# A change to a kernel

A Trainium2 kernel in Tile. Each change is traced through the code before it is run; then its result is given, and at the end why.

## The reference

~~~python
import numpy as np
import jax
import jax.numpy as jnp
def _softmax(x, axis=-1):
    return jax.nn.softmax(x, axis=axis)
def _gelu(x):
    return jax.nn.gelu(x, approximate=True)
def _silu(x):
    return jax.nn.silu(x)
def _sigmoid(x):
    return jax.nn.sigmoid(x)
def _layernorm(x, axis=-1, eps=1e-05):
    m = jnp.mean(x, axis=axis, keepdims=True)
    v = jnp.var(x, axis=axis, keepdims=True)
    return (x - m) / jnp.sqrt(v + eps)
def _scatter_add(tgt, idx, src, axis=0):
    return tgt.at[idx].add(src)
def _segment_sum(src, seg, n):
    return jax.ops.segment_sum(src, seg, n)
kernel_name = 'mk_macaron_d1_jaxref_r8_2f255a'
def setup_inputs(seed: int=0):
    np.random.seed(seed)
    _w = jnp.asarray
    def _L0_attn_setup():
        import jax, jax.numpy as jnp
        import numpy as np
        D_INNER = 256
        D_STATE = 16
        key = jax.random.key(seed)
        k1, k2 = jax.random.split(key)
        B, L = (4, 256)
        x = jax.random.normal(k1, (B, L, D_INNER), dtype=jnp.float32)
        A_init = jnp.arange(1, D_STATE + 1, dtype=jnp.float32)
        A_log = jnp.log(jnp.broadcast_to(A_init[None, :], (D_INNER, D_STATE)))
        D = jnp.ones((D_INNER,), dtype=jnp.float32)
        fan_in = D_INNER
        bound = 1.0 / np.sqrt(fan_in)
        W_xproj = jax.random.uniform(k2, (D_INNER + 2 * D_STATE, D_INNER), minval=-bound, maxval=bound, dtype=jnp.float32)
        return {'x': x, 'A_log': A_log, 'D': D, 'W_xproj': W_xproj}
    _L0_attn_in = _L0_attn_setup()
    def _L0_ffn_setup():
        import jax, jax.numpy as jnp
        import numpy as np
        E, TOPK, H, I, NSH = (8, 2, 256, 640, 2)
        B, S = (2, 128)
        key = jax.random.key(seed)
        ks = jax.random.split(key, 8)
        sc = 0.02
        return {'x': jax.random.normal(ks[0], (B, S, H), dtype=jnp.float32), 'w_router': jax.random.normal(ks[1], (E, H), dtype=jnp.float32), 'wg': jax.random.normal(ks[2], (E, I, H), dtype=jnp.float32) * sc, 'wu': jax.random.normal(ks[3], (E, I, H), dtype=jnp.float32) * sc, 'wd': jax.random.normal(ks[4], (E, H, I), dtype=jnp.float32) * sc, 'sg': jax.random.normal(ks[5], (NSH, I, H), dtype=jnp.float32) * sc, 'su': jax.random.normal(ks[6], (NSH, I, H), dtype=jnp.float32) * sc, 'sd': jax.random.normal(ks[7], (NSH, H, I), dtype=jnp.float32) * sc}
    _L0_ffn_in = _L0_ffn_setup()
    _d = {'L0_attn_x': _L0_attn_in['x'], 'L0_attn_A_log': _L0_attn_in['A_log'], 'L0_attn_D': _L0_attn_in['D'], 'L0_attn_W_xproj': _L0_attn_in['W_xproj'], 'L0_ffn_w_router': _L0_ffn_in['w_router'], 'L0_ffn_wg': _L0_ffn_in['wg'], 'L0_ffn_wu': _L0_ffn_in['wu'], 'L0_ffn_wd': _L0_ffn_in['wd'], 'L0_ffn_sg': _L0_ffn_in['sg'], 'L0_ffn_su': _L0_ffn_in['su'], 'L0_ffn_sd': _L0_ffn_in['sd']}
    _x0 = _d['L0_attn_x']
    _d['L0_attn_x'] = jax.random.normal(jax.random.fold_in(jax.random.key(seed), 1), (4, 256, 256), dtype=_x0.dtype)
    del _x0
    return _d
def reference(L0_attn_x, L0_attn_A_log, L0_attn_D, L0_attn_W_xproj, L0_ffn_w_router, L0_ffn_wg, L0_ffn_wu, L0_ffn_wd, L0_ffn_sg, L0_ffn_su, L0_ffn_sd):
    def _L0_attn_ref(x, A_log, D, W_xproj):
        import jax, jax.numpy as jnp
        import numpy as np
        D_INNER = 256
        D_STATE = 16
        Bsz, L, Dm = x.shape
        N = A_log.shape[1]
        x_proj = jnp.einsum('bld,ed->ble', x, W_xproj)
        dt = jax.nn.softplus(x_proj[..., :Dm])
        B_ssm = x_proj[..., Dm:Dm + N]
        C_ssm = x_proj[..., Dm + N:]
        A = -jnp.exp(A_log)
        def step(h, inp):
            x_t, dt_t, B_t, C_t = inp
            A_bar = jnp.exp(dt_t[..., None] * A)
            B_bar = dt_t[..., None] * B_t[:, None, :]
            h = A_bar * h + B_bar * x_t[..., None]
            y_t = jnp.einsum('bdn,bn->bd', h, C_t) + D * x_t
            return (h, y_t)
        xs = (jnp.swapaxes(x, 0, 1), jnp.swapaxes(dt, 0, 1), jnp.swapaxes(B_ssm, 0, 1), jnp.swapaxes(C_ssm, 0, 1))
        h0 = jnp.zeros((Bsz, Dm, N), dtype=x.dtype)
        _, ys = jax.lax.scan(step, h0, xs)
        return jnp.swapaxes(ys, 0, 1)
    def _L0_ffn_ref(x, w_router, wg, wu, wd, sg, su, sd):
        import jax, jax.numpy as jnp
        import numpy as np
        E, TOPK, H, I, NSH = (8, 2, 256, 640, 2)
        B, S = (2, 128)
        b, s, h = x.shape
        xt = x.reshape(-1, h)
        T = xt.shape[0]
        logits = jnp.einsum('th,eh->te', xt.astype(jnp.float32), w_router.astype(jnp.float32))
        scores = jax.nn.sigmoid(logits)
        topk_w, topk_i = jax.lax.top_k(scores, TOPK)
        topk_w = topk_w / jnp.sum(topk_w, axis=-1, keepdims=True)
        comb = jnp.zeros((T, E), dtype=xt.dtype)
        comb = comb.at[jnp.arange(T)[:, None], topk_i].add(topk_w.astype(xt.dtype))
        gate = jax.nn.silu(jnp.einsum('th,eih->tei', xt, wg))
        up = jnp.einsum('th,eih->tei', xt, wu)
        expert_out = jnp.einsum('tei,ehi->teh', gate * up, wd)
        out = jnp.einsum('te,teh->th', comb, expert_out)
        sgate = jax.nn.silu(jnp.einsum('th,jih->tji', xt, sg))
        sup = jnp.einsum('th,jih->tji', xt, su)
        out = out + jnp.einsum('tji,jhi->th', sgate * sup, sd)
        return out.reshape(b, s, h)
    x = L0_attn_x
    x = x + 0.5 * _L0_ffn_ref(_layernorm(x, axis=-1), L0_ffn_w_router, L0_ffn_wg, L0_ffn_wu, L0_ffn_wd, L0_ffn_sg, L0_ffn_su, L0_ffn_sd)
    x = x + _L0_attn_ref(_layernorm(x, axis=-1), L0_attn_A_log, L0_attn_D, L0_attn_W_xproj)
    x = x + 0.5 * _L0_ffn_ref(_layernorm(x, axis=-1), L0_ffn_w_router, L0_ffn_wg, L0_ffn_wu, L0_ffn_wd, L0_ffn_sg, L0_ffn_su, L0_ffn_sd)
    return x
_drawn_inputs = setup_inputs
def setup_inputs(seed=0):
    import zlib
    import numpy as np
    out = dict(_drawn_inputs(seed))
    spreads = {'L0_attn_D': (1.0, 0.2)}
    factors = {'L0_ffn_w_router': 4.585, 'L0_ffn_wg': 3.966, 'L0_ffn_wu': 3.882, 'L0_ffn_wd': 3.939}
    for name, (base, spread) in spreads.items():
        noise = np.random.default_rng([zlib.crc32(name.encode()), seed]).standard_normal(out[name].shape)
        drawn = base * np.exp(spread * noise) if base else spread * noise
        out[name] = jnp.asarray(drawn.astype(out[name].dtype))
    for name, factor in factors.items():
        out[name] = (out[name] * factor).astype(out[name].dtype)
    return out
~~~

## The kernel

This version passes the check below. Parts that the changes do not touch are left out, as marked.

~~~python
from contextlib import ExitStack, contextmanager
import concourse.bass as bass
import concourse.tile as tile
from concourse import mybir
from concourse.masks import make_identity
from concourse._compat import with_exitstack
F32 = mybir.dt.float32
F16 = mybir.dt.float16
I32 = mybir.dt.int32
AF = mybir.ActivationFunctionType
ALU = mybir.AluOpType
AX = mybir.AxisListType
PSUM = bass.MemoryType.PSUM
DRAM = bass.MemoryType.DRAM
P = 128
T = 1024
H = 256
E = 8
NSH = 2
I = 640
NI = I // P
G2 = 2 * I
NB = 4
NT = T // P
NS = 16
NMORE = (2 * T) // P - 1
NBLK = E + NMORE
ROW = 2 * H
SX = 2.0 ** 11
SW = 2.0 ** 8
SH = 2.0 ** 4
SGU = 1.0 / (SX * SW)
SHU = SH * SGU
SY = 0.5 / (SH * SW)
LMIN = -87.25
DPRE = 5
PLO = ()
LNACT = ()
BIG = 1.5 * P * 2.0 ** 23
S1N = 3
FIRST = (11, 4)
WIN = (40, 17, 17)
AHEAD = 4
FRONT = 2
LAG = 2
RGU = 5
YB = 1
MIX = (10, 10)
DS = 3, (3, 4)
DW = 1, (2, 2)
SB = (2, 3, 1, 1)
HB = 3
BB = 3
NAB = 2
NUSUAL = 12
ALIAS = {"kv": "r_gt", "hotb": "r_eq", "bs": "r_pr", "mp": "r_gt", "nbk": "r_gt"}
CHUNKS = ((0, 256), (512, 256), (1024, 128))
PASSES = ((0, 0), (0, 1), (1, 0))
def _drain(g):
    for _ in g:
        pass
def _interleave(*gens):
    live = [[g, n, 0] for g, n in gens]
    while live:
        best = min(live, key=lambda s: s[2] / s[1])
        try:
            next(best[0])
            best[2] += 1
        except StopIteration:
            live.remove(best)
@with_exitstack
def kernel_body(ctx: ExitStack, tc: tile.TileContext, x, wgu, wd, wr, wx, alog, dvec, out):
    nc = tc.nc
    pool = lambda name, bufs, **kw: ctx.enter_context(tc.tile_pool(name=name, bufs=bufs, **kw))
# ... lines 75 to 77 left out
    sm = pool("small", 2)
    dp = pool("dram", 1, space=DRAM)
    w_s = wp.tile([P, NSH, 3, 2, G2], F16, name="w_s")
    w_r = wp.tile([P, E, 3, 2, G2], F16, name="w_r")
    xa = cp.tile([P, NT, H], F32, name="xa")
    x_t = x.rearrange("b (t p) h -> p (b t) h", p=P)
    out_r = out.rearrange("b l h -> (b l) h")
    def region(i):
        return w_s[:, i] if i < NSH else w_r[:, i - NSH]
    LAST = NSH + E - 1
    def load_expert(i, last):
        e = E + i if i < NSH else i - NSH
        srcs = wgu[e, :, 0], wgu[e, :, 1], wd[e].rearrange("p c h -> p (c h)")
        view = lambda j, n: region(j)[:, n].rearrange("p a c -> p (a c)").bitcast(F32)
        raws = [view(i + 1, n) for n in range(3)] if i < LAST else [view(i, 1), view(i, 2), last]
        for n in range(3) if i < LAST else (2, 0, 1):
            nc.sync.dma_start(raws[n], srcs[n])
            yield
        raws_of[i] = raws
    raws_of = {}
    def split_expert(i):
        for n, raw in enumerate(raws_of[i]):
            hi, lo = region(i)[:, n, 0], region(i)[:, n, 1]
            if (i, n) in PLO:
                nc.scalar.activation(raw, raw, AF.Copy, scale=SW)
# ... lines 103 to 111 left out
    wr_sb = cp.tile([P, 2, E], F32, name="wr_sb")
# ... lines 113 to 116 left out
    a_neg = cp.tile([P, 2, NS], F32, name="a_neg")
    nc.sync.dma_start(a_neg, alog)
    id32 = cp.tile([P, P], F32, name="id32")
    make_identity(nc, id32)
    id16 = cp.tile([P, P], F16, name="id16")
    nc.vector.tensor_copy(id16, id32)
    mhalf = cp.tile([P, 2], F32, name="mhalf")
    nc.vector.memset(mhalf, -0.5)
    ones16 = cp.tile([P, P], F16, name="ones16")
    nc.vector.memset(ones16, 1.0)
    tri16 = cp.tile([P, P], F16, name="tri16")
# ... lines 128 to 130 left out
    low = cp.tile([P, E, E], F16, name="low")
# ... lines 132 to 134 left out
    def iota(shape, pattern, base, mult, name):
        t = cp.tile(shape, F32, name=name)
        nc.gpsimd.iota(t, pattern, base=base, channel_multiplier=mult, allow_small_or_imprecise_dtypes=True)
        return t
# ... lines 139 to 142 left out
    row = cp.tile([P, P], F16, name="row")
    nc.gpsimd.iota(row, [[-1, P]], base=0, channel_multiplier=0, allow_small_or_imprecise_dtypes=True)
    chain = cp.tile([P, E * NT], F16, name="chain")
    nc.vector.memset(chain, 1.0)
    nc.vector.memset(chain.rearrange("p (e t) -> p e t", t=NT)[:, :, 0:1], 0.0)
    ones8 = cp.tile([P, E], F32, name="ones8")
    nc.vector.memset(ones8, 1.0)
    vals = cp.tile([P, 2, NT, E], F32, name="vals")
    xs = [dp.tile([T, ROW], F16, name=f"xs{f}") for f in range(2)]
    acc = [dp.tile([T + P, H], F32, name=f"acc{f}") for f in range(2)]
    bc_d = [dp.tile([2 * NS, 256], F32, name=f"bc_d{b}") for b in range(NB)]
    def layernorm(b, tg, scale=1.0):
        xn = sm.tile([P, 2, H], F32, tag="xn", name=f"xn_{tg}{b}", bufs=1)
        st = sm.tile([P, 2, 6], F32, tag="lnst", name=f"lnst_{tg}{b}")
        mv = sm.tile([P, 2, 2], F32, tag="lnmv", name=f"lnmv_{tg}{b}")
        rs = sm.tile([P, 2], F32, tag="lnrs", name=f"lnrs_{tg}{b}")
# ... lines 159 to 163 left out
        if tg in LNACT:
            nb = sm.tile([P, 2], F32, tag="lnnb", name=f"lnnb_{tg}{b}")
# ... lines 166 to 174 left out
    def transpose32(bank, xn, tg, b):
        pt = bank(f"pt32_{tg}{b}")
        for k in range(2):
            for i in range(2):
                nc.tensor.transpose(pt[:, k * 256 + i * P:k * 256 + (i + 1) * P],
                                    xn[:, i, k * P:(k + 1) * P], id32)
        xnT = sm.tile([P, 2, 256], F32, tag="xnT", name=f"xnT_{tg}{b}")
        nc.scalar.activation(xnT.rearrange("p k l -> p (k l)"), pt, AF.Copy)
        return xnT
    def split_tokens(rows, xn):
        for i in range(2):
            nc.scalar.activation(rows[:, i, 0:H], xn[:, i], AF.Copy)
            nc.gpsimd.tensor_tensor(rows[:, i, H:2 * H], xn[:, i], rows[:, i, 0:H], ALU.subtract)
    def shared_xT(bank, rows, tg, b):
        pt = bank(f"pt16_{tg}{b}", F16, 1024)
        for hl in range(2):
            for k in range(2):
                for i in range(2):
                    o = (hl * 2 + k) * 256 + i * P
                    c = hl * H + k * P
                    nc.tensor.transpose(pt[:, o:o + P], rows[:, i, c:c + P], id16)
        xT = xtp.tile([P, 2, 2, 256], F16, tag="xT", name=f"xT_{tg}{b}")
        nc.scalar.activation(xT.rearrange("p a k l -> p (a k l)"), pt, AF.Copy)
        return xT
    def logits(lg, o, xnT):
        for i in range(2):
            for k in range(2):
                nc.tensor.matmul(lg[:, o + i * E:o + (i + 1) * E], xnT[:, k, i * P:(i + 1) * P], wr_sb[:, k],
                                 start=k == 0, stop=k == 1)
    def routing(rp, f):
        new = lambda shape, s, dt: rp.tile(shape, dt, tag=f"q_{s}", name=f"{s}{f}", bufs=1)
        q = {"cum": new([P, NT, E] if f else [P, E * NT], "cum", F16), "sel": new([P, 2, NT, E], "sel", F16),
             "kk": new([P, 2, NT], "kk", F32), "val": new([P, 2, NT, 3], "val", F16),
             "nrf": new([P, 2, NT], "nrf", F16), "first": new([P, 2, NT], "first", F16)}
        if f:
            nc.vector.memset(q["cum"][:, NT - 1], 0.0)
            q["last"] = q["cum"][:, NT - 1]
        else:
            q["last"] = q["cum"].rearrange("p (e t) -> p e t", t=NT)[:, :, NT - 1]
            q["head"] = q["cum"].rearrange("p (e t) -> p e t", t=NT)[:, :, 1]
        nc.vector.tensor_copy(q["val"][:, :, :, 0], tok1)
        return q
    def route(rp, bank, lg, q, f, t0, nt):
        nm = lambda s: f"{s}_{f}_{t0}"
        tmp = lambda shape, s, dt=F32: rp.tile(shape, dt, tag=f"r_{s}", name=nm(s), bufs=1)
        N = nt * E
# ... lines 221 to 224 left out
        nc.scalar.activation(ex, ex, AF.Exp, scale=-1.0 / SX)
# ... lines 226 to 288 left out
    def finalize(rp, bank, q, f):
        nm = lambda s: f"{s}_{f}"
        new = lambda shape, s, dt=F32: sm.tile(shape, dt, tag=f"z_{s}", name=nm(s), bufs=1)
        tmp = lambda shape, s, dt=F32: rp.tile(shape, dt, tag=ALIAS.get(s, f"z_{s}"), name=nm(s), bufs=1)
# ... lines 293 to 295 left out
            nc.tensor.matmul(cnt[:, E:2 * E], ones16, q["head"], start=True, stop=True)
        hots = []
        for a in range(2):
            hot = rp.tile([P, NT, P], F16, tag="hh", name=nm(f"hot{a}"), bufs=HB)
# ... lines 300 to 310 left out
        nb = tmp([P, E], "nb")
        nc.vector.tensor_reduce(nb, nbk, AX.X, ALU.add)
        end = tmp([P, E], "end")
        nc.vector.tensor_tensor_scan(end, ones8, nb, 0.0, ALU.mult, ALU.add)
        nc.vector.tensor_tensor(nb, end, nb, ALU.subtract)
        bs = tmp([P, 2 * NT, E], "bs")
        nc.vector.tensor_tensor(bs, q["sel"].rearrange("p a t e -> p (a t) e"),
                                nb[:, None].to_broadcast([P, 2 * NT, E]), ALU.mult)
        bk = tmp([P, 2 * NT], "bk")
        nc.vector.tensor_reduce(bk, bs, AX.X, ALU.add)
        nc.vector.scalar_tensor_tensor(bk, bk, float(P), q["kk"].rearrange("p a t -> p (a t)"), ALU.mult, ALU.add)
        full = [P, 2 * NT, NMORE]
        nc.vector.tensor_tensor(hot[:, :, E:], bk.unsqueeze(2).to_broadcast(full),
                                jblk[:, None].to_broadcast(full), ALU.is_equal)
        full = [P, 2 * NT, 3, NBLK]
        kv = tmp(full, "kv", F16)
        nc.vector.tensor_tensor(kv, hot[:, :, None].to_broadcast(full),
                                q["val"].rearrange("p a t c -> p (a t) c").unsqueeze(3).to_broadcast(full),
                                ALU.mult)
        pm = bank(nm("pm"))
        for i in range(2 * NT):
            nc.tensor.matmul(pm[:, :3 * NBLK], hots[i // NT][:, i % NT],
                             kv[:, i].rearrange("p c j -> p (c j)"), start=i == 0, stop=i == 2 * NT - 1)
        le = tmp([1, NMORE, E], "le")
        full = [1, NMORE, E]
        nc.vector.scalar_tensor_tensor(le, end[0:1, None, :].to_broadcast(full), float(P),
                                       jblk[0:1, :, None].to_broadcast(full), ALU.mult, ALU.is_lt)
        bef = tmp([1, NMORE], "bef")
        nc.vector.tensor_reduce(bef, le, AX.X, ALU.add)
        be = new([1, NMORE], "be", I32)
        nc.vector.tensor_scalar(be, bef, float(E - 1), None, ALU.min)
        mp = tmp([P, 3, NBLK], "mp")
        nc.vector.tensor_copy(mp.rearrange("p c j -> p (c j)"), pm[:, :3 * NBLK])
        src = new([P, NBLK], "src", I32)
        nc.vector.tensor_scalar(src, mp[:, 0], -1.0, 0.0, ALU.add, ALU.max)
        wt = new([P, NBLK], "wt")
        nc.vector.tensor_tensor(wt, mp[:, 1], mp[:, 2], ALU.add)
        nc.vector.tensor_scalar(wt, wt, SY / SX, None, ALU.mult)
        pad = tmp([P, NBLK], "pad")
        nc.vector.tensor_scalar(pad, mp[:, 0], 0.5, dump, ALU.is_lt, ALU.mult)
        dst = new([P, NBLK], "dst", I32)
        nc.vector.tensor_tensor(dst, pad, src, ALU.add)
        used = new([1, 1], "used", I32)
        if f == 0:
            over = tmp([1, 1], "over")
            nc.vector.tensor_reduce(over, cnt[0:1, E:2 * E], AX.X, ALU.max)
            nc.vector.tensor_scalar(over, over, P + 0.5, float(2 * NBLK), ALU.is_gt, ALU.mult)
            nc.vector.tensor_tensor(used, over, end[0:1, E - 1:E], ALU.add)
        else:
            nc.vector.tensor_copy(used, end[0:1, E - 1:E])
        return be, src, dst, wt, used
    def expert(e):
        return e if isinstance(e, int) else bass.ds(e, 1)
    def block_load(rp, bank, plan, f, j):
        xb = rp.tile([P, ROW], F16, tag="xb", name=f"xb_{f}{j}", bufs=4)
        nc.gpsimd.indirect_dma_start(xb, None, xs[f][:, :], bass.IndirectOffsetOnAxis(plan[1][:, j:j + 1], 0))
        return xb
    def block_front(rp, plan, f, j, xb):
        xbT = rp.tile([P, 4, P], F16, tag="xbT", name=f"xbT_{f}{j}", bufs=3)
        nc.sync.dma_start_transpose(xbT, xb)
        return xbT
    def block_up(rp, bank, f, j, ev, xbT, hs, c):
        c0, w = CHUNKS[c]
        gu = bank("gu", f"gu_{f}{j}{c}")
        n = 0
        for k in range(2):
            for xi, wi in PASSES:
                nc.tensor.matmul(gu[:, :2 * w], xbT[:, xi * 2 + k],
                                 w_r[:, expert(ev), k, wi, c0:c0 + 2 * w],
                                 start=n == 0, stop=n == 5)
                n += 1
        sg = rp.tile([P, 256], F32, tag="sg", name=f"sg_{f}{j}{c}")
        nc.scalar.activation(sg[:, :w], gu[:, :w], AF.Silu, scale=SGU)
        nc.vector.scalar_tensor_tensor(sg[:, :w], gu[:, w:2 * w], SHU, sg[:, :w], ALU.mult, ALU.mult)
        hi, lo = (hs[:, q * I + c0 // 2:q * I + c0 // 2 + w] for q in range(2))
        nc.scalar.activation(hi, sg[:, :w], AF.Copy)
        nc.vector.tensor_tensor(lo, sg[:, :w], hi, ALU.subtract)
    def block_turn(rp, f, j, hs):
        hT = rp.tile([P, 2 * NI, P], F16, tag="hT", name=f"hT_{f}{j}", bufs=3)
        nc.sync.dma_start_transpose(hT, hs)
        return hT
    def block_down(rp, bank, plan, f, j, ev, hT):
        py = bank("y", f"py_{f}{j}")
        for c in range(NI):
            nc.tensor.matmul(py, hT[:, c], w_r[:, expert(ev), 2, :, c * H:(c + 1) * H],
                             start=c == 0, stop=False)
            nc.tensor.matmul(py[:, :H], hT[:, NI + c], w_r[:, expert(ev), 2, 0, c * H:(c + 1) * H],
                             start=False, stop=c == NI - 1)
        yo = rp.tile([P, H], F32, tag="yo", name=f"yo_{f}{j}")
        nc.scalar.activation(yo, py[:, :H], AF.Copy, scale=plan[3][:, j:j + 1])
        nc.vector.scalar_tensor_tensor(yo, py[:, H:], plan[3][:, j:j + 1], yo, ALU.mult, ALU.add)
        nc.gpsimd.indirect_dma_start(acc[f][:, :], bass.IndirectOffsetOnAxis(plan[2][:, j:j + 1], 0), yo, None,
                                     compute_op=ALU.add)
    def preload(plan, f):
        x2 = sm.tile([P, FRONT, ROW], F16, tag="xn", name=f"xb_{f}", bufs=1)
        t2 = sm.tile([P, FRONT, 4, P], F16, tag="xnT", name=f"xbT_{f}")
        for j in range(FRONT):
            nc.gpsimd.indirect_dma_start(x2[:, j], None, xs[f][:, :],
                                         bass.IndirectOffsetOnAxis(plan[1][:, j:j + 1], 0))
            nc.sync.dma_start_transpose(t2[:, j], x2[:, j])
        return {j: t2[:, j] for j in range(FRONT)}
    def run_blocks(rp, bank, plan, f, j0, j1, pre):
        xb = {j: block_load(rp, bank, plan, f, j) for j in range(j0 + len(pre), min(j0 + AHEAD, j1))}
        xbT = dict(pre) or {j: block_front(rp, plan, f, j, xb.pop(j)) for j in range(j0, min(j0 + FRONT, j1))}
        ev, hT = {}, {}
        for j in range(j0, j1 + LAG):
            if j < j1:
                ev[j] = j
                if j >= E:
                    ev[j] = nc.tensor.value_load(plan[0][0:1, j - E:j - E + 1], min_val=0, max_val=E - 1)
                hs = rp.tile([P, 2 * I], F16, tag="hs", name=f"hs_{f}{j}")
                for c in range(3):
                    block_up(rp, bank, f, j, ev[j], xbT[j], hs, c)
                hT[j] = block_turn(rp, f, j, hs)
            if j + FRONT < j1:
                xbT[j + FRONT] = block_front(rp, plan, f, j + FRONT, xb.pop(j + FRONT))
            if j + AHEAD < j1:
                xb[j + AHEAD] = block_load(rp, bank, plan, f, j + AHEAD)
            if j - LAG >= j0:
                block_down(rp, bank, plan, f, j - LAG, ev.pop(j - LAG), hT.pop(j - LAG))
            yield
    @contextmanager
    def block_pools(name, gu, y):
        with tc.tile_pool(name=f"rps{name}", bufs=1, space=PSUM) as rps, \
                tc.tile_pool(name=f"routed{name}", bufs=2) as rp:
            nbuf = {"gu": gu, "y": y}
            yield rp, lambda tag, name, dt=F32, w=512: rps.tile([P, w], dt, tag=tag, name=name, bufs=nbuf[tag])
    def rare(plan, f):
        used = nc.values_load(plan[4][0:1, 0:1], min_val=NMORE + 1 - E, max_val=NMORE + 2 * NBLK)
        with tc.If(used > NUSUAL):
            with block_pools(f"_{f}", 6, 2) as (rp, bank):
                _drain(run_blocks(rp, bank, plan, f, E, NBLK, {}))
            nc.vector.tensor_copy(plan[2][:, E:], dump.to_broadcast([P, NMORE]))
    def shared_ffn(sh, gub, yb, xT, f, b, tanh, depth, bufs):
        def up(s, c):
            gu = gub(f"sgu_{f}{b}{s}{c}")
            blk = min(c // 2, 2)
            w = CHUNKS[blk][1]
            go = CHUNKS[blk][0] + (c - 2 * blk) * P
            for q, o in enumerate((go, go + w)):
                n = 0
                for k in range(2):
                    for xi, wi in PASSES:
                        nc.tensor.matmul(gu[:, q * 256:(q + 1) * 256], w_s[:, s, k, wi, o:o + P],
                                         xT[:, xi, k], start=n == 0, stop=n == 5)
                        n += 1
            th = sh.tile([P, 256], F32, tag="sth", name=f"sth_{f}{b}{s}{c}", bufs=bufs[0])
            if tanh:
                nc.scalar.activation(th, gu[:, :256], AF.Tanh, scale=0.5 * SGU)
                nc.vector.scalar_tensor_tensor(th, th, 1.0, gu[:, :256], ALU.add, ALU.mult)
                nc.vector.scalar_tensor_tensor(th, th, 0.5 * SGU * SHU, gu[:, 256:], ALU.mult, ALU.mult)
            else:
                nc.scalar.activation(th, gu[:, :256], AF.Silu, scale=SGU)
                nc.vector.scalar_tensor_tensor(th, gu[:, 256:], SHU, th, ALU.mult, ALU.mult)
            hT = sh.tile([P, 2, 256], F16, tag="shT", name=f"shT_{f}{b}{s}{c}", bufs=bufs[1])
            nc.scalar.activation(hT[:, 0], th, AF.Copy)
            nc.gpsimd.tensor_tensor(hT[:, 1], th, hT[:, 0], ALU.subtract)
            return hT
        py = yb(f"spy_{f}{b}")
        def down(s, c, hT):
            for i in range(2):
                for n, (hi, wi) in enumerate(PASSES):
                    nc.tensor.matmul(py[:, i * H:(i + 1) * H], hT[:, hi, i * P:(i + 1) * P],
                                     w_s[:, s, 2, wi, c * H:(c + 1) * H],
                                     start=s == 0 and c == 0 and i == 0 and n == 0,
                                     stop=s == NSH - 1 and c == NI - 1 and n == 2, skip_group_check=True)
        pend = []
        for s in range(NSH):
            for c in range(NI):
                pend.append((s, c, up(s, c)))
                if len(pend) > depth:
                    down(*pend.pop(0))
# ... lines 483 to 485 left out
        xv = xa[:, 2 * b:2 * b + 2].rearrange("p t h -> p (t h)")
        nc.vector.scalar_tensor_tensor(xv, py, SY, xv, ALU.mult, ALU.add)
        yield
    def ssm_pre(ap, bank, dtxb, b):
        xn = layernorm(b, "s")
        xnT = transpose32(bank, xn, "s", b)
        yield
        pb = bank(f"pb_{b}")
        for k in range(2):
            nc.tensor.matmul(pb[:2 * NS, :256], wx_sb[:, k, H:], xnT[:, k], start=k == 0, stop=k == 1)
        bc = ap.tile([2 * NS, 256], F32, tag="bc", name=f"bc_{b}", bufs=1)
        nc.vector.tensor_copy(bc, pb[:2 * NS, :256])
        nc.sync.dma_start(bc_d[b], bc)
        yield
        pd = bank(f"pd_{b}")
        for m in range(2):
            for k in range(2):
                nc.tensor.matmul(pd[:, m * 256:(m + 1) * 256], wx_sb[:, k, m * P:(m + 1) * P], xnT[:, k],
                                 start=k == 0, stop=k == 1)
        dt = ap.tile([P, 2, 256], F32, tag="dt", name=f"dt_{b}")
        dtf = dt.rearrange("p m l -> p (m l)")
        nc.scalar.activation(dtf, pd, AF.Abs)
        nc.scalar.activation(dtf, dtf, AF.Exp, scale=-1.0)
        nc.scalar.activation(dtf, dtf, AF.Ln, bias=1.0)
        nc.vector.scalar_tensor_tensor(dtf, pd, 0.0, dtf, ALU.max, ALU.add)
        yield
        dtx = dtxb(f"dtx_{b}")
        nc.vector.tensor_tensor(dtx, dtf, xnT.rearrange("p m l -> p (m l)"), ALU.mult)
        return dt, dtx, xnT
    def ssm_slices(ap, abb, py, b, dt, dtx, xnT):
        def head(n):
            bb = ap.tile([P, 256], F32, tag="bb", name=f"bb_{b}{n}", bufs=BB)
            cb = ap.tile([P, 256], F32, tag="cb", name=f"cb_{b}{n}", bufs=BB)
            nc.sync.dma_start(bb, bc_d[b][n:n + 1].to_broadcast([P, 256]))
            nc.sync.dma_start(cb, bc_d[b][NS + n:NS + n + 1].to_broadcast([P, 256]))
            ab = abb[n % len(abb)]
            for m in range(2):
                nc.scalar.activation(ab[:, m * 256 + 1:(m + 1) * 256], dt[:, m, 1:], AF.Exp,
                                     scale=a_neg[:, m, n:n + 1])
            hh = ap.tile([P, 2, 256], F32, tag="hh", name=f"hh_{b}{n}", bufs=HB)
            nc.vector.tensor_tensor(hh, dtx.rearrange("p (m l) -> p m l", m=2),
                                    bb[:, None].to_broadcast([P, 2, 256]), ALU.mult)
            return hh, cb, ab
        for m in range(2):
            nc.scalar.activation(xnT[:, m], xnT[:, m], AF.Copy, scale=d_sb[:, m:m + 1])
        nc.tensor.matmul(py, id32, xnT.rearrange("p m l -> p (m l)"), start=True, stop=False)
        nxt = head(0)
        for n in range(NS):
            hh, cb, ab = nxt
            if n + 1 < NS:
                nxt = head(n + 1)
            hf = hh.rearrange("p m l -> p (m l)")
            nc.vector.tensor_tensor_scan(hf, ab, hf, 0.0, ALU.mult, ALU.add)
            nc.gpsimd.tensor_tensor(hh, hh, cb[:, None].to_broadcast([P, 2, 256]), ALU.mult)
            nc.tensor.matmul(py, id32, hf, start=False, stop=n == NS - 1)
            yield
    def ssm_post(op, bank, py, b):
        yT = op.tile([P, 2, 256], F32, tag="io", name=f"yT_{b}", bufs=1)
        nc.scalar.activation(yT.rearrange("p m l -> p (m l)"), py, AF.Copy)
        pt = bank(f"pty_{b}")
        for i in range(2):
            for m in range(2):
                nc.tensor.transpose(pt[:, i * 256 + m * P:i * 256 + (m + 1) * P],
                                    yT[:, m, i * P:(i + 1) * P], id32)
        xv = xa[:, 2 * b:2 * b + 2].rearrange("p t h -> p (t h)")
        nc.vector.tensor_tensor(xv, pt, xv, ALU.add)
    xT1 = {}
    with tc.tile_pool(name="aps", bufs=1, space=PSUM) as aps, tc.tile_pool(name="stage", bufs=1) as stp:
        mk = lambda tag, bufs: (lambda name, dt=F32, w=512: aps.tile([P, w], dt, tag=tag, name=name, bufs=bufs))
        bank, gub, yb, rbank = mk("t", SB[0]), mk("gu", SB[1]), mk("y", SB[2]), mk("r", SB[3])
        lg = mk("lg", 1)("lg_0")
        rows = stp.tile([P, NT, ROW], F16, name="rows0")
        q0 = routing(stp, 0)
        plans = []
        pres = []
        zero = stp.tile([P, P], F32, name="zero")
        nc.gpsimd.memset(zero, 0.0)
        xn = layernorm(0, "f0", SX)
        split_tokens(rows[:, 0:2], xn)
        nc.sync.dma_start(xs[0][0:2 * P].rearrange("(t p) c -> p t c", p=P), rows[:, 0:2])
        xT1[0] = shared_xT(bank, rows[:, 0:2], "f0", 0)
        for i in range(LAST):
            _drain(load_expert(i, None))
        last = load_expert(LAST, stp.tile([P, G2], F32, name="raw"))
        next(last)
        wx_sb = cp.tile([P, 2, H + 2 * NS], F32, name="wx_sb")
        d_sb = cp.tile([P, 2], F32, name="d_sb")
        def dispatch0():
            logits(lg, 0, transpose32(bank, xn, "f0", 0))
            yield
            for b in range(1, NB):
                xb = layernorm(b, "f0", SX)
                split_tokens(rows[:, 2 * b:2 * b + 2], xb)
                nc.sync.dma_start(xs[0][2 * b * P:(2 * b + 2) * P].rearrange("(t p) c -> p t c", p=P),
                                  rows[:, 2 * b:2 * b + 2])
                logits(lg, 2 * b * E, transpose32(bank, xb, "f0", b))
                yield
            route(stp, rbank, lg, q0, 0, 0, NT)
            nc.scalar.activation(a_neg, a_neg, AF.Exp)
            nc.gpsimd.tensor_scalar(a_neg, a_neg, -1.0, 1.0, ALU.mult, ALU.mult)
            yield
            plans.append(finalize(stp, rbank, q0, 0))
            pres.append(preload(plans[0], 0))
            yield
        def s1():
            for b in range(S1N):
                if b:
                    xT1[b] = shared_xT(bank, rows[:, 2 * b:2 * b + 2], "f0", b)
                yield from shared_ffn(stp, gub, yb, xT1[b], 0, b, False, *DS)
            for b in range(S1N, NB):
                xT1[b] = shared_xT(bank, rows[:, 2 * b:2 * b + 2], "f0", b)
            yield
        def splits():
            for i in range(LAST):
                for n, _ in enumerate(split_expert(i)):
                    if i == LAST - 1 and n:
                        next(last, None)
                    yield
            _drain(last)
            nc.sync.dma_start(acc[0].rearrange("(p j) (g h) -> p (j g) h", p=P, g=2),
                              zero[:, None, :].to_broadcast([P, 2 * NT + 2, P]))
            yield from split_expert(LAST)
            nc.sync.dma_start(wx_sb, wx)
            nc.sync.dma_start(d_sb, dvec)
            nc.sync.dma_start(acc[1][T:T + P].rearrange("p (g h) -> p g h", g=2),
                              zero[:, None, :].to_broadcast([P, 2, P]))
        d0 = dispatch0()
        for _ in range(DPRE):
            next(d0)
        sp = splits()
        for _ in range(3):
            next(sp)
        _interleave((s1(), S1N * 11), (d0, 1000), (sp, 30))
    rare(plans[0], 0)
    mid = ExitStack()
    ops = mid.enter_context(tc.tile_pool(name="ops", bufs=1, space=PSUM))
    op = mid.enter_context(tc.tile_pool(name="op", bufs=2))
    pbank = lambda name, dt=F32, w=512: ops.tile([P, w], dt, tag="p", name=name)
    dtxb = lambda name, dt=F32, w=512: ops.tile([P, w], dt, tag="dtx", name=name)
    state = {}
    def combine(b):
        ra = op.tile([P, 2, H], F32, tag="io", name=f"ra_{b}", bufs=1)
        nc.sync.dma_start(ra, acc[0][2 * b * P:(2 * b + 2) * P].rearrange("(t p) h -> p t h", p=P))
        xv = xa[:, 2 * b:2 * b + 2]
        nc.vector.tensor_tensor(xv, ra, xv, ALU.add)
    def pre(b):
        combine(b)
        yield
        state[b] = yield from ssm_pre(op, pbank, dtxb, b)
    with block_pools("0", RGU, YB) as (rp, bank):
        blocks = run_blocks(rp, bank, plans[0], 0, 0, E + NUSUAL, pres[0])
        for _ in range(E + LAG):
            next(blocks)
        p0 = pre(0)
        _interleave((blocks, MIX[0]), (p0, MIX[1]))
    with tc.tile_pool(name="cps", bufs=1, space=PSUM) as cps, tc.tile_pool(name="ssm", bufs=2) as ap:
        mk = lambda tag, bufs: (lambda name, dt=F32, w=512: cps.tile([P, w], dt, tag=tag, name=name, bufs=bufs))
        bank, gub, yb, pyb, rbank = mk("t", 1), mk("gu", 2), mk("y", 1), mk("py", 1), mk("r", 1)
        abb = [ap.tile([P, 512], F32, name=f"ab{i}", bufs=1) for i in range(NAB)]
        for ab in abb:
            nc.vector.memset(ab.rearrange("p (m l) -> p m l", m=2)[:, :, 0:1], 0.0)
        q1 = routing(ap, 1)
        def slices(b):
            py = pyb(f"ppy_{b}")
            yield from ssm_slices(ap, abb, py, b, *state[b])
            ssm_post(op, bank, py, b)
            yield
        def prep(b):
            xn = layernorm(b, "f1", SX)
            xnT = transpose32(bank, xn, "f1", b)
            rows = ap.tile([P, 2, ROW], F16, tag="rows", name=f"rows1_{b}", bufs=1)
            lg = rbank(f"lg_1{b}")
            logits(lg, 0, xnT)
            split_tokens(rows, xn)
            yield
            xT1[b] = shared_xT(bank, rows, "f1", b)
            yield
            nc.sync.dma_start(xs[1][2 * b * P:(2 * b + 2) * P].rearrange("(t p) c -> p t c", p=P), rows)
            route(ap, bank, lg, q1, 1, 2 * b, 2)
            if b == NB - 1:
                plans.append(finalize(ap, bank, q1, 1))
                pres.append(preload(plans[1], 1))
            yield
        def s2(b):
            if b < 0:
                yield from shared_ffn(ap, gub, yb, xT1[NB + b], 0, NB + b, True, *DW)
            else:
                yield from prep(b)
                yield from shared_ffn(ap, gub, yb, xT1[b], 1, b, True, *DW)
                nc.sync.dma_start(acc[1][2 * b * P:(2 * b + 2) * P].rearrange("(t p) h -> p t h", p=P),
                                    xa[:, 2 * b:2 * b + 2])
                yield
        early = [s2(b) for b in range(S1N - NB, -1)]
        def ahead():
            for g in early:
                yield from g
        _drain(ahead())
        for b in range(NB):
            def chain(b=b):
                yield from slices(b)
            gens = [(chain(), WIN[1]), (s2(b - 1), WIN[2])]
            if b + 1 < NB:
                gens.insert(0, (pre(b + 1), WIN[0]))
            _interleave(*gens)
        _drain(s2(NB - 1))
    mid.close()
    rare(plans[1], 1)
    with block_pools("1", 6, 2) as (rp, bank):
        _drain(run_blocks(rp, bank, plans[1], 1, 0, E + NUSUAL, pres[1]))
    nc.sync.dma_start(out_r.rearrange("(p r) h -> p (r h)", p=P), acc[1][0:T].rearrange("(p r) h -> p (r h)", p=P))
def _layout(inputs):
    import numpy as np
    g = {k[3:]: np.asarray(v) for k, v in inputs.items()}
    wg = np.concatenate([g["ffn_wg"], g["ffn_sg"]]).transpose(0, 2, 1)
# ... lines 700 to 704 left out
    wd = np.concatenate([g["ffn_wd"], g["ffn_sd"]]).transpose(0, 2, 1)
    wd = wd.reshape(E + NSH, NI, P, H).transpose(0, 2, 1, 3)
    halves = lambda a: a.reshape((2, P) + a.shape[1:]).swapaxes(0, 1)
    arrays = {
# ... lines 709 to 715 left out
    }
    return {k: np.ascontiguousarray(v) for k, v in arrays.items()}
def build(arrays):
    import concourse.bacc as bacc
    nc = bacc.Bacc("TRN2", target_bir_lowering=False, num_devices=1)
    args = [nc.dram_tensor(k, a.shape, mybir.dt.from_np(a.dtype), kind="ExternalInput").ap()
            for k, a in arrays.items()]
    args.append(nc.dram_tensor("out", (NB, 256, H), F32, kind="ExternalOutput").ap())
    with tile.TileContext(nc, schedule_with_timeline_sim=True) as tc:
        kernel_body(tc, *args)
    return nc
def kernel(**inputs):
    from concourse.bass_utils import run_bass_kernel_spmd
    arrays = _layout(inputs)
    nc = build(arrays)
    r = run_bass_kernel_spmd(nc, [arrays], core_ids=[0])
    return r.results[0]["out"]
~~~

## The check

Each version is built for the chip and then run in the instruction-level simulator with its race detector on. The run must end, and the outputs must be finite and agree with the reference within bounds. A version can fail by a data race, a semaphore race, a deadlock, NaN or inf, wrong values, a read of memory that it has not written, or a refusal by the build. The simulator fills memory that was never written with NaN and refuses most reads of bytes that still belong to an earlier tile. Tile gives a tile its slot at its first write; tiles of one tag take their slots in the order in which the code first writes them, while other ready work may be reordered; a deadlock over slots is found when the kernel is built.

## Change 1, to the kernel above

~~~diff
--- before.py
+++ after.py
@@ -43,9 +43,12 @@
 AHEAD = 4
 FRONT = 2
 LAG = 2
-RGU = 5
-YB = 1
+BUFS = ((2, 2, 2, 2, 1), (4, 3, 2, 3, 2))
+G0 = (4, 1)
+SS0 = (2, 1, 1, 1)
 MIX = (10, 10)
+SKIP = 0
+LOP = (2,)
 DS = 3, (3, 4)
 DW = 1, (2, 2)
 SB = (2, 3, 1, 1)
@@ -359,17 +362,25 @@
         else:
             nc.vector.tensor_copy(used, end[0:1, E - 1:E])
         return be, src, dst, wt, used
+    def gated(th, gate, up, tanh):
+        if tanh:
+            nc.scalar.activation(th, gate, AF.Tanh, scale=0.5 * SGU)
+            nc.vector.scalar_tensor_tensor(th, th, 1.0, gate, ALU.add, ALU.mult)
+            nc.vector.scalar_tensor_tensor(th, th, 0.5 * SGU * SHU, up, ALU.mult, ALU.mult)
+        else:
+            nc.scalar.activation(th, gate, AF.Silu, scale=SGU)
+            nc.vector.scalar_tensor_tensor(th, up, SHU, th, ALU.mult, ALU.mult)
     def expert(e):
         return e if isinstance(e, int) else bass.ds(e, 1)
     def block_load(rp, bank, plan, f, j):
-        xb = rp.tile([P, ROW], F16, tag="xb", name=f"xb_{f}{j}", bufs=4)
+        xb = rp.tile([P, ROW], F16, tag="xb", name=f"xb_{f}{j}", bufs=BUFS[f][0])
         nc.gpsimd.indirect_dma_start(xb, None, xs[f][:, :], bass.IndirectOffsetOnAxis(plan[1][:, j:j + 1], 0))
         return xb
     def block_front(rp, plan, f, j, xb):
-        xbT = rp.tile([P, 4, P], F16, tag="xbT", name=f"xbT_{f}{j}", bufs=3)
+        xbT = rp.tile([P, 4, P], F16, tag="xbT", name=f"xbT_{f}{j}", bufs=BUFS[f][1])
         nc.sync.dma_start_transpose(xbT, xb)
         return xbT
-    def block_up(rp, bank, f, j, ev, xbT, hs, c):
+    def block_up(rp, bank, f, j, ev, xbT, hs, c, tanh):
         c0, w = CHUNKS[c]
         gu = bank("gu", f"gu_{f}{j}{c}")
         n = 0
@@ -380,13 +391,12 @@
                                  start=n == 0, stop=n == 5)
                 n += 1
         sg = rp.tile([P, 256], F32, tag="sg", name=f"sg_{f}{j}{c}")
-        nc.scalar.activation(sg[:, :w], gu[:, :w], AF.Silu, scale=SGU)
-        nc.vector.scalar_tensor_tensor(sg[:, :w], gu[:, w:2 * w], SHU, sg[:, :w], ALU.mult, ALU.mult)
+        gated(sg[:, :w], gu[:, :w], gu[:, w:2 * w], tanh)
         hi, lo = (hs[:, q * I + c0 // 2:q * I + c0 // 2 + w] for q in range(2))
         nc.scalar.activation(hi, sg[:, :w], AF.Copy)
-        nc.vector.tensor_tensor(lo, sg[:, :w], hi, ALU.subtract)
+        (nc.gpsimd if tanh and c in LOP else nc.vector).tensor_tensor(lo, sg[:, :w], hi, ALU.subtract)
     def block_turn(rp, f, j, hs):
-        hT = rp.tile([P, 2 * NI, P], F16, tag="hT", name=f"hT_{f}{j}", bufs=3)
+        hT = rp.tile([P, 2 * NI, P], F16, tag="hT", name=f"hT_{f}{j}", bufs=BUFS[f][3])
         nc.sync.dma_start_transpose(hT, hs)
         return hT
     def block_down(rp, bank, plan, f, j, ev, hT):
@@ -396,7 +406,7 @@
                              start=c == 0, stop=False)
             nc.tensor.matmul(py[:, :H], hT[:, NI + c], w_r[:, expert(ev), 2, 0, c * H:(c + 1) * H],
                              start=False, stop=c == NI - 1)
-        yo = rp.tile([P, H], F32, tag="yo", name=f"yo_{f}{j}")
+        yo = rp.tile([P, H], F32, tag="yo", name=f"yo_{f}{j}", bufs=BUFS[f][4])
         nc.scalar.activation(yo, py[:, :H], AF.Copy, scale=plan[3][:, j:j + 1])
         nc.vector.scalar_tensor_tensor(yo, py[:, H:], plan[3][:, j:j + 1], yo, ALU.mult, ALU.add)
         nc.gpsimd.indirect_dma_start(acc[f][:, :], bass.IndirectOffsetOnAxis(plan[2][:, j:j + 1], 0), yo, None,
@@ -409,7 +419,7 @@
                                          bass.IndirectOffsetOnAxis(plan[1][:, j:j + 1], 0))
             nc.sync.dma_start_transpose(t2[:, j], x2[:, j])
         return {j: t2[:, j] for j in range(FRONT)}
-    def run_blocks(rp, bank, plan, f, j0, j1, pre):
+    def run_blocks(rp, bank, plan, f, j0, j1, pre, tanh=NBLK):
         xb = {j: block_load(rp, bank, plan, f, j) for j in range(j0 + len(pre), min(j0 + AHEAD, j1))}
         xbT = dict(pre) or {j: block_front(rp, plan, f, j, xb.pop(j)) for j in range(j0, min(j0 + FRONT, j1))}
         ev, hT = {}, {}
@@ -418,9 +428,9 @@
                 ev[j] = j
                 if j >= E:
                     ev[j] = nc.tensor.value_load(plan[0][0:1, j - E:j - E + 1], min_val=0, max_val=E - 1)
-                hs = rp.tile([P, 2 * I], F16, tag="hs", name=f"hs_{f}{j}")
+                hs = rp.tile([P, 2 * I], F16, tag="hs", name=f"hs_{f}{j}", bufs=BUFS[f][2])
                 for c in range(3):
-                    block_up(rp, bank, f, j, ev[j], xbT[j], hs, c)
+                    block_up(rp, bank, f, j, ev[j], xbT[j], hs, c, j >= tanh)
                 hT[j] = block_turn(rp, f, j, hs)
             if j + FRONT < j1:
                 xbT[j + FRONT] = block_front(rp, plan, f, j + FRONT, xb.pop(j + FRONT))
@@ -455,13 +465,7 @@
                                          xT[:, xi, k], start=n == 0, stop=n == 5)
                         n += 1
             th = sh.tile([P, 256], F32, tag="sth", name=f"sth_{f}{b}{s}{c}", bufs=bufs[0])
-            if tanh:
-                nc.scalar.activation(th, gu[:, :256], AF.Tanh, scale=0.5 * SGU)
-                nc.vector.scalar_tensor_tensor(th, th, 1.0, gu[:, :256], ALU.add, ALU.mult)
-                nc.vector.scalar_tensor_tensor(th, th, 0.5 * SGU * SHU, gu[:, 256:], ALU.mult, ALU.mult)
-            else:
-                nc.scalar.activation(th, gu[:, :256], AF.Silu, scale=SGU)
-                nc.vector.scalar_tensor_tensor(th, gu[:, 256:], SHU, th, ALU.mult, ALU.mult)
+            gated(th, gu[:, :256], gu[:, 256:], tanh)
             hT = sh.tile([P, 2, 256], F16, tag="shT", name=f"shT_{f}{b}{s}{c}", bufs=bufs[1])
             nc.scalar.activation(hT[:, 0], th, AF.Copy)
             nc.gpsimd.tensor_tensor(hT[:, 1], th, hT[:, 0], ALU.subtract)
@@ -512,17 +516,17 @@
         dtx = dtxb(f"dtx_{b}")
         nc.vector.tensor_tensor(dtx, dtf, xnT.rearrange("p m l -> p (m l)"), ALU.mult)
         return dt, dtx, xnT
-    def ssm_slices(ap, abb, py, b, dt, dtx, xnT):
+    def ssm_slices(ap, abb, py, b, dt, dtx, xnT, bufs=(HB, BB, BB)):
         def head(n):
-            bb = ap.tile([P, 256], F32, tag="bb", name=f"bb_{b}{n}", bufs=BB)
-            cb = ap.tile([P, 256], F32, tag="cb", name=f"cb_{b}{n}", bufs=BB)
+            bb = ap.tile([P, 256], F32, tag="bb", name=f"bb_{b}{n}", bufs=bufs[1])
+            cb = ap.tile([P, 256], F32, tag="cb", name=f"cb_{b}{n}", bufs=bufs[2])
             nc.sync.dma_start(bb, bc_d[b][n:n + 1].to_broadcast([P, 256]))
             nc.sync.dma_start(cb, bc_d[b][NS + n:NS + n + 1].to_broadcast([P, 256]))
             ab = abb[n % len(abb)]
             for m in range(2):
                 nc.scalar.activation(ab[:, m * 256 + 1:(m + 1) * 256], dt[:, m, 1:], AF.Exp,
                                      scale=a_neg[:, m, n:n + 1])
-            hh = ap.tile([P, 2, 256], F32, tag="hh", name=f"hh_{b}{n}", bufs=HB)
+            hh = ap.tile([P, 2, 256], F32, tag="hh", name=f"hh_{b}{n}", bufs=bufs[0])
             nc.vector.tensor_tensor(hh, dtx.rearrange("p (m l) -> p m l", m=2),
                                     bb[:, None].to_broadcast([P, 2, 256]), ALU.mult)
             return hh, cb, ab
@@ -539,6 +543,11 @@
             nc.gpsimd.tensor_tensor(hh, hh, cb[:, None].to_broadcast([P, 2, 256]), ALU.mult)
             nc.tensor.matmul(py, id32, hf, start=False, stop=n == NS - 1)
             yield
+    def scan_coefs(ap, n):
+        abb = [ap.tile([P, 512], F32, name=f"ab{i}", bufs=1) for i in range(n)]
+        for ab in abb:
+            nc.vector.memset(ab.rearrange("p (m l) -> p m l", m=2)[:, :, 0:1], 0.0)
+        return abb
     def ssm_post(op, bank, py, b):
         yT = op.tile([P, 2, 256], F32, tag="io", name=f"yT_{b}", bufs=1)
         nc.scalar.activation(yT.rearrange("p m l -> p (m l)"), py, AF.Copy)
@@ -632,18 +641,23 @@
         combine(b)
         yield
         state[b] = yield from ssm_pre(op, pbank, dtxb, b)
-    with block_pools("0", RGU, YB) as (rp, bank):
-        blocks = run_blocks(rp, bank, plans[0], 0, 0, E + NUSUAL, pres[0])
+    with block_pools("0", *G0) as (rp, bank), tc.tile_pool(name="ssm0", bufs=1) as ap, \
+            tc.tile_pool(name="ssm0p", bufs=1, space=PSUM) as aps:
+        blocks = run_blocks(rp, bank, plans[0], 0, 0, E + NUSUAL, pres[0], E + LAG + SKIP)
         for _ in range(E + LAG):
             next(blocks)
-        p0 = pre(0)
-        _interleave((blocks, MIX[0]), (p0, MIX[1]))
+        abb = scan_coefs(ap, SS0[3])
+        def ssm0():
+            yield from pre(0)
+            py = aps.tile([P, 512], F32, name="ppy_0")
+            yield from ssm_slices(ap, abb, py, 0, *state[0], bufs=SS0[:3])
+            ssm_post(op, pbank, py, 0)
+            yield
+        _interleave((ssm0(), MIX[1]), (blocks, MIX[0]))
     with tc.tile_pool(name="cps", bufs=1, space=PSUM) as cps, tc.tile_pool(name="ssm", bufs=2) as ap:
         mk = lambda tag, bufs: (lambda name, dt=F32, w=512: cps.tile([P, w], dt, tag=tag, name=name, bufs=bufs))
         bank, gub, yb, pyb, rbank = mk("t", 1), mk("gu", 2), mk("y", 1), mk("py", 1), mk("r", 1)
-        abb = [ap.tile([P, 512], F32, name=f"ab{i}", bufs=1) for i in range(NAB)]
-        for ab in abb:
-            nc.vector.memset(ab.rearrange("p (m l) -> p m l", m=2)[:, :, 0:1], 0.0)
+        abb = scan_coefs(ap, NAB)
         q1 = routing(ap, 1)
         def slices(b):
             py = pyb(f"ppy_{b}")
@@ -675,15 +689,13 @@
                 nc.sync.dma_start(acc[1][2 * b * P:(2 * b + 2) * P].rearrange("(t p) h -> p t h", p=P),
                                     xa[:, 2 * b:2 * b + 2])
                 yield
-        early = [s2(b) for b in range(S1N - NB, -1)]
+        early = [s2(b) for b in range(S1N - NB, 0)]
         def ahead():
             for g in early:
                 yield from g
-        _drain(ahead())
-        for b in range(NB):
-            def chain(b=b):
-                yield from slices(b)
-            gens = [(chain(), WIN[1]), (s2(b - 1), WIN[2])]
+        _interleave((ahead(), FIRST[0]), (pre(1), FIRST[1]))
+        for b in range(1, NB):
+            gens = [(slices(b), WIN[1]), (s2(b - 1), WIN[2])]
             if b + 1 < NB:
                 gens.insert(0, (pre(b + 1), WIN[0]))
             _interleave(*gens)
~~~

### Trace

1. The hunks in order.
- Constants: `RGU`, `YB` go; `BUFS`, `G0 = (4, 1)`, `SS0 = (2, 1, 1, 1)`, `SKIP = 0`, `LOP = (2,)` come.
- `gated` holds the silu and tanh forms.
- `xb`, `xbT`, `hs`, `hT`, `yo` take depths from `BUFS[f]`; `block_up` takes `tanh` and may put `lo` on GpSimd.
- `shared_ffn` calls `gated`.
- `ssm_slices` takes `bufs` for `hh`, `bb`, `cb`.
- `scan_coefs(ap, n)` makes `n` tiles `ab{i}` and zeroes columns 0 and 256.
- The block phase of f=0 opens `ssm0` (SBUF) and `ssm0p` (PSUM), and runs all of batch 0's SSM beside the blocks.
- The last phase runs `s2(-1)` with `pre(1)`, then b = 1..3.

2. `gated`. The tanh form gives g(1+tanh(g·SGU/2)) · 0.5·SGU·SHU · up, which equals silu(g·SGU)·SHU·up. Each Vector instruction has one PSUM input, `gate` or `up`, and `th` in SBUF. This is legal and equal in value. With `tanh` = 8+2+0 = 10, blocks 10..19 use it. For c = 2, `lo`, `sg` and `hi` are all in SBUF, so the GpSimd subtraction touches no PSUM. Closed.

3. Does `BUFS[0] = (2, 2, 2, 2, 1)` close a slot cycle? In the main run `pre` holds blocks 0 and 1, so `xb` 2 and 3 fill two slots.
- Trip j=0: front(2) frees xb 2, then load(4) takes it.
- Trip j=2: `hT` 2 needs the slot of hT 0, whose last reader is `block_down` of block 0, written later in the same trip. That down needs only hT 0, one `y` bank and one `yo`, none of which waits on hT 2. The wait resolves by running the down first.
- Trip j=2 also fronts xbT 4 into xbT 2's slot, whose reader up(2) is already written.
- Trip j=19 loads nothing, and trips 20, 21 only run downs.
- In `rare`, loads 8..11 meet two slots; load 10 waits for front(8), which waits on nothing of load 10.
No cycle appears.

4. PSUM in the block phase: `gu` 4 + `y` 1 + `p` 1 + `dtx` 1 + `ppy_0` 1 = 8 banks, exactly the eight that exist. The last phase has 1+2+1+1+1 plus 2 = 8, as before.

5. SBUF in the block phase, per partition: xb 2048, xbT 2048, sg 2048, hs 5120, hT 5120, yo 1024 = 17408. The `ssm0` pool: hh 4096, bb 1024, cb 1024, ab 2048 = 8192. Sum 25600. The unchanged last phase sits on the same outer pools with bb 3072, cb 3072, hh 6144, ab 4096, rows 2048, sth 2048, shT 2048 = 22528, then `kv` 16·3·23·2 = 2208, `bs` 512, `le` 480 and the q tiles (cum 128, sel 256, kk 64, val 96), 26272 before the remaining temporaries. The new peak is below one that already fits.

6. Is `acc[0]` complete for batch 0 when `combine(0)` is written? Ten `next(blocks)` calls cover j = 0..9, so downs 0..7 are written. The printed part of `finalize` takes the maximum of `cnt` over `q["head"]`, and a count above 128 raises `used` by 46, so `rare` runs and later destinations become `dump`. `route` and part of `finalize` are left out; the printed lines support that batch 0 lies in blocks 0..7 otherwise. Running `ssm0` first in the interleave does not move it before down(7).

7. Order of the last phase. `early` is now `[s2(-1)]`, the shared part for batch 3. It ends before `pre(3)`, which starts at b = 2. `slices(1)` uses `state[1]` from `pre(1)`, finished before the loop. `s2(0)` reads `xa` tiles 0, 1 after `ssm_post` of batch 0. Closed. The names `ap`, `aps`, `abb` are rebound only after the generators using them are drained.

8. `ssm_slices` with `bufs=SS0[:3]` = (2, 1, 1). At n=0, `nxt = head(1)` writes `cb` 1 into the only slot, while cb 0's reader, `nc.gpsimd.tensor_tensor(hh, hh, cb...)`, is written later. That reader needs scan 0 and hh 0; scan 0 needs nothing of cb 1. The `bb` slot is freed by the product inside head(0). hh 1 has its own slot, and hh 2 waits for the matmul of trip 0, already written. No deadlock; these are separate tiles, so the slot wait keeps values apart.

9. The coefficients: `abb = scan_coefs(ap, SS0[3])` with `SS0[3]` = 1 makes one tile, ab0. Is one enough for a head that runs one trip ahead? `ab = abb[n % len(abb)]` gives ab0 for every n. This is the same tile object, not a new tile of a tag, so no slot wait separates one n from the next; only program order counts.
- Before the loop: head(0) writes exp(dt·a_neg[0]) to ab0.
- n=0: `hh, cb, ab = nxt`, then `nxt = head(n + 1)` writes exp(dt·a_neg[1]) over ab0. Only then comes `nc.vector.tensor_tensor_scan(hf, ab, hf, ...)`, which reads ab0 holding state 1's coefficients.
- n=7: head(8) overwrites first, so scan 7 decays with state 8's.
- n=14: scan 14 reads state 15's.
- n=15: no head follows, and scan 15 reads its own.
With `NAB = 2`, head(n+1) writes the other tile, so the old code kept head(n)'s values until scan n.

10. Does the dependency tracking rescue or block this? The writes come first in program order, then the read, so the tracked order is write 0, write 1, read. All accesses are ordered, with no race, and every byte is written: columns 0 and 256 stay zero from the memset, the rest is exp of a finite number.

11. Size. `A_log` is log(1..16), so state n+1 should decay with exp(-(n+1)·dt) and gets exp(-(n+2)·dt). With dt from softplus, mostly around 0.7, the first state's factor drops from about 0.5 to about 0.25. Fifteen of sixteen states of batch 0 are wrong, and y for batch 0 feeds `xa`, then the second routing and FFN. The error is far above rounding.

12. Forecast. The depth cuts, banks and bytes close. The one certain fault is the single coefficient tile under a head that runs one trip ahead: finite, ordered and wrong on every schedule. The build and the run should end, and the comparison should fail on batch 0.

Verdict before the run: it gives wrong values (chance of passing: 3 in 100).

### Result

The version gave wrong values.

~~~text
output 0 (4, 256, 256): relative error 3.555e-02 (under 2e-2 is asked for); farthest at (0, 44, 43): 5.687687873840332 for 9.492781639099121
~~~

## Trying a fix

Step 9 found it: `SS0[3]` = 1 makes `head(n + 1)` overwrite ab0 before scan n. The message fits: 3.555e-02 against 2e-2, farthest at (0, 44, 43), in batch 0. With one tile the next head must follow the scan; a second tile would cost 2048 bytes per partition.

~~~diff
--- before.py
+++ after.py
@@ -537,8 +537,10 @@
         for n in range(NS):
             hh, cb, ab = nxt
-            if n + 1 < NS:
+            if n + 1 < NS and len(abb) > 1:
                 nxt = head(n + 1)
             hf = hh.rearrange("p m l -> p (m l)")
             nc.vector.tensor_tensor_scan(hf, ab, hf, 0.0, ALU.mult, ALU.add)
+            if n + 1 < NS and len(abb) == 1:
+                nxt = head(n + 1)
             nc.gpsimd.tensor_tensor(hh, hh, cb[:, None].to_broadcast([P, 2, 256]), ALU.mult)
             nc.tensor.matmul(py, id32, hf, start=False, stop=n == NS - 1)
~~~

For batch 0, scan n now reads ab0 before `head(n + 1)` writes it, and the tracked read-then-write order keeps the Exp behind the scan. Batches 1 to 3 keep two tiles and the early head. No bytes or banks are added. `cb` still has one slot whose reader is written after the next load, as in the run that ended. What remains is a second value fault hidden under the first, which seems unlikely. Chance of passing: 93 in 100.

The patched version passed the check.

The run confirms that the order scan first, next head second gives right values with one tile, and that the build accepts it; the patched version was not run on a chip. The patch cures the fault. It leaves batch 0 without the overlap of the next Exp with the current scan, which one tile cannot hold. `SS0[3]` = 2 is another place to mend; whether its bytes fit was not tested.

## Why change 1 failed

The deciding rule comes from the code: a tile reused as one object holds what the last write in program order left, and Tile's dependency tracking keeps that order. Before the change `NAB = 2` protected the scan, since the head one trip ahead wrote the other tile. A chip would be harmed too (not run): the order is in the program itself, and no timing restores the lost coefficients.

The trace in hindsight. The forecast was right, by the real cause. Steps 9 and 10 decided it and hold: the order of the accesses, and the absence of a race or NaN. Step 11 placed the damage rightly in batch 0. Step 6 rested partly on the left-out lines of `route` and `finalize`, and step 11's dt near 0.7 was an estimate. The failing run reached the comparison, which settles the doubts of steps 3 to 5 and 8 about slots and space. The patched version passed with the slots, banks and tiles unchanged, so the check shows no second fault hidden under the first.

To carry over. When a list of hand-rotated tiles is shortened and the index is taken modulo its length, count how many trips the producer runs ahead of the reader: a head one trip ahead, written before the current trip's reader, needs two tiles, because the reused tile object gets no slot wait that would keep the old values.
